# A change to a kernel

A Trainium2 kernel in raw Bass. Each change is traced through the code before it is run; then its result is given, and at the end why.

## The inputs

The reference program's inputs, by name, type and shape:

~~~text
x: float32 [16, 64, 256]
ctx_2048: float32 [16, 64, 256]
mask_BxS2_bk0: bool [16, 64]
g_xattn: float32 [2]
g_ffn: float32 [2]
L0_xattn_w: float32 [256]
L0_xattn_u: float32 [256]
L0_ffn_w_gate_up: float32 [2048, 256]
L0_ffn_w_proj: float32 [256, 1024]
L1_ffn_weight: float32 [256, 256]
L1_ffn_weight_scale: float32 []
L1_ffn_bias: float32 [256]
~~~

## The kernel

This version passes the check below. Parts that the changes do not touch are left out, as marked.

~~~python
from contextlib import ExitStack
import concourse.bass as bass
from concourse import mybir
from concourse.alu_op_type import AluOpType as ALU
ACT = mybir.ActivationFunctionType
AX_X = mybir.AxisListType.X
F32 = mybir.dt.float32
BF16 = mybir.dt.bfloat16
FP16 = mybir.dt.float16
U16 = mybir.dt.uint16
U8 = mybir.dt.uint8
P = 128
LN_EPS = 1e-5
RMS_EPS = 2.0 ** -23
GROUP = 64
SCALE_MIN = 1e-8
# ... lines 17 to 20 left out
FP8_LEAST_NORMAL = 2.0 ** -6
FP8_MAGIC = 1.5 * 2.0 ** 20
MASKED = 1e30
def gated_blocks(nc, x, ctx_in, mask, g_xattn, g_ffn, w_decay, u_bonus, w_gate_up, w_proj,
                 w_lin, w_lin_scale, b_lin, out):
    B, T, C = x.shape
    H = w_proj.shape[1]
    NTOK = B * T
    TILES = NTOK // P
    CHUNKS = 2
    TPC = TILES // CHUNKS
    CT = TPC * P
    BPC = B // CHUNKS
    CH = C // P
    HT = H // P
    RG = 4
    PAIRS = 6
    PARTS = [(0, TPC, 2), (TPC, TPC // 2, 4), (TPC + TPC // 2, TPC // 2, 6)]
    GU_PAIRS = 4
    assert (C, T, H, CT) == (256, 64, 1024, 512)
    with ExitStack() as ctx:
        def sb(name, shape, dt=F32):
            return ctx.enter_context(nc.sbuf_tensor(name, shape, dt))
        def sem(name):
            return ctx.enter_context(nc.semaphore(name))
        ps = ctx.enter_context(nc.psum_tensor("ps", [P, 8, 512], F32))
# ... lines 47 to 55 left out
        wscale = sb("wscale", [P, PAIRS, 1024], BF16)
        wmask = sb("wmask", [P, 2, 1024], BF16)
        wsign = sb("wsign", [P, 2, 1024], BF16)
        ident = sb("ident", [P, P])
# ... lines 60 to 76 left out
        tg = sb("tg", [P, 4])
# ... lines 78 to 80 left out
        GV = sb("GV", [P, CHUNKS * CH, BPC, T])
        SV = sb("SV", [P, CHUNKS * CH, CT])
        S1 = sb("S1", [P, CHUNKS * CH, CT])
# ... lines 84 to 97 left out
        hbuf = sb("hbuf", [P, 2, CT])
        sq = sb("sq", [P, 2, CT])
        sqsum = sb("sqsum", [P, CHUNKS, CT])
# ... lines 101 to 116 left out
        wls = sb("wls", [P, 1])
        wl = sb("wl", [P, CH, C])
        wl_parts = sb("wl_parts", [P, 3, CH, C], BF16)
        amax = sb("amax", [P, len(PARTS)])
        amax1 = sb("amax1", [P, 1])
        amax_all = sb("amax_all", [P, 1])
        fscale = sb("fscale", [P, 1])
        finv = sb("finv", [P, 1])
        hhi = wgu_raw.rearrange("p g r c -> p (g r c)").bitcast(FP16).rearrange("p (h j t) -> p h j t", h=CHUNKS, j=HT)
        hlo = GR.rearrange("p g k b t -> p (g k b t)").bitcast(FP16).rearrange("p (h j t) -> p h j t", h=CHUNKS, j=HT)
# ... lines 127 to 135 stand in the diff
        xq = wabs[:, 0:2, :]
        res = xs
        in_x = [sem("in_x0"), sem("in_x1")]
# ... lines 139 to 172 left out
        res_ready = [sem(f"res_ready{i}") for i in range(4)]
# ... lines 174 to 182 left out
        wsum_ps = sem("wsum_ps")
        wsc_raw = sem("wsc_raw")
        wsc_ready = sem("wsc_ready")
# ... lines 186 to 194 left out
        xnT_ps = sem("xnT_ps")
# ... lines 196 to 202 left out
        sq_ready = sem("sq_ready")
        hlo_ready = sem("hlo_ready")
        sqsum_ready = sem("sqsum_ready")
# ... lines 206 to 209 left out
        qT_ps = sem("qT_ps")
# ... lines 211 to 219 left out
        xn3T_ready = sem("xn3T_ready")
        amax_ready = sem("amax_ready")
        amax_done = sem("amax_done")
        wlT_ps = sem("wlT_ps")
# ... lines 224 to 232 stand in the diff
        out_t = out.rearrange("b t c -> (b t) c").rearrange("(i p) c -> p i c", p=P)
        wgu_t = w_gate_up.rearrange("(g r p) c -> g p r c", g=RG, p=P)
        wp_t = w_proj.rearrange("(d p) h -> p d h", p=P)
        wlin_t = w_lin.rearrange("(o p) i -> p o i", p=P)
# ... lines 237 to 242 stand in the diff
            for h in range(CHUNKS):
                sp.dma_start(xs[:, h * TPC:(h + 1) * TPC, :], x_t[:, h * TPC:(h + 1) * TPC, :]).then_inc(in_x[h], 16)
                if h == 0:
                    sp.dma_start(w_row[:, :], w_decay.rearrange("(a c) -> a c", a=1)).then_inc(in_cols, 16)
                    with nc.allow_non_contiguous_dma(reason="256 channel values onto the partitions"):
                        sp.dma_start(wcol[:, :], w_decay.rearrange("(c p) -> p c", p=P)).then_inc(in_cols, 16)
                        sp.dma_start(ucol[:, :], u_bonus.rearrange("(c p) -> p c", p=P)).then_inc(in_cols, 16)
                sp.dma_start(ctx_sb[:, h * TPC:(h + 1) * TPC, :], ctx_t[:, h * TPC:(h + 1) * TPC, :]).then_inc(in_ctx[h], 16)
                g = ROW_GROUPS[h]
                sp.dma_start(wgu_raw[:, g, :, :], wgu_t[g]).then_inc(in_wgu[g], 16)
            for g in ROW_GROUPS[2:]:
                sp.dma_start(wgu_raw[:, g, :, :], wgu_t[g]).then_inc(in_wgu[g], 16)
            sp.dma_start(wp_raw[:, :, :], wp_t).then_inc(in_wp, 16)
            sp.dma_start(wlin_raw[:, :, :], wlin_t).then_inc(in_wlin, 16)
            sp.dma_start(bias_bc[:, :], b_lin.partition_broadcast(P)).then_inc(in_bias, 16)
            for s in range(2):
                sp.dma_start(mask_u8[64 * s:64 * s + 64, :, :], mask_t[s].partition_broadcast(64)).then_inc(in_mask, 16)
            for k in range(4):
                sp.wait_ge(fin_ready, k + 1)
                sp.dma_start(out_t[:, 2 * k:2 * k + 2, :], res[:, 2 * k:2 * k + 2, :]).then_inc(out_done, 16)
            sp.wait_ge(out_done, 64)
        @block.gpsimd
        def _(pool):
            own = [0]
            def link(ins):
# ... lines 268 to 270 left out
            pool.memset(ident[:, :], 0.0).then_inc(ident_0, 1)
# ... lines 272 to 284 left out
            def power(stage, first, n, count):
                tiles = slice(first, first + n)
                pool.wait_ge(mv_ready[stage], count)
                link(pool.tensor_scalar(ve[:, stage, tiles], mv[:, stage, tiles, 1], LN_EPS, 1.0, ALU.add, ALU.mult))
                pool.tensor_tensor(rstd[:, stage, tiles], ve[:, stage, tiles], minus_half[:, 0:n],
                                   ALU.pow).then_inc(rstd_ready[stage], 1)
            def quant_there_0(p):
                b = p % 2
                pool.wait_ge(wsc_ready, p + 1)
                pool.wait_ge(wsum_ps, p + 1)
                if p >= 2:
                    pool.wait_ge(wq_ready, p - 1)
                pool.tensor_tensor(wmask[:, b, :], wscale[:, p, :], wabs[:, p, :], ALU.subtract).then_inc(wdiff_ready, 1)
            def quant_there_1(p):
# ... lines 299 to 301 left out
                pool.tensor_tensor(wmask[:, b, :], wmask[:, b, :], wsign[:, b, :], ALU.mult).then_inc(wmag_ready[1], 1)
            def wkv_products(k):
# ... lines 304 to 307 left out
                pool.tensor_tensor(GV[:, k, :, 1:T], Gs[:, k, :, 1:T], v[:, :, 0:T - 1], ALU.mult).then_inc(GV_ready, 1)
            def wkv_out(k):
                pool.wait_ge(Rv_ready, k + 1)
                pool.tensor_tensor(num[:, k, :, :], num[:, k, :, :], SV[:, k, :].rearrange("p (b t) -> p b t", t=T),
                                   ALU.add).then_inc(num_ready, 1)
                pool.wait_ge(num_ready, k + 1)
                pool.wait_ge(inv_ready, k + 1)
                pool.tensor_tensor(y[:, k, :], num[:, k, :, :].rearrange("p b t -> p (b t)"), den[:, k, :],
                                   ALU.mult).then_inc(y_ready, 1)
# ... lines 317 to 319 left out
            for c in range(CH):
                pool.tensor_scalar(dec[:, c, :], dec[:, c, :], decay[:, c:c + 1], 0.0, ALU.mult,
                                   ALU.add).then_inc(dec_ready, 1)
            power(0, TPC, TPC, 2)
            wkv_products(0)
            wkv_products(1)
# ... lines 326 to 333 stand in the diff
            pool.partition_all_reduce(gmax_all[:, :], gmax[:, :], P, bass.bass_isa.ReduceOp.max).then_inc(gmax_done, 1)
            quant_there_0(3)
            quant_there_1(3)
            pool.wait_ge(in_mask, 32)
            link(pool.tensor_scalar(mask_f[:, :, :], mask_u8[:, :, :], 1.0, 0.0, ALU.mult, ALU.add))
            pool.memset(E[:, :, :], 0.0)
            pool.tensor_scalar(mask_add[:, :, :], mask_f[:, :, :], -1.0, MASKED, ALU.add, ALU.mult).then_inc(const_ready, 1)
# ... lines 341 to 343 left out
            def weight_part(n):
                if n == 0:
                    pool.wait_ge(wl_f, 1)
                    ins = pool.tensor_scalar(wl_parts[:, 0, :, :], wl[:, :, :], 1.0, 0.0, ALU.mult, ALU.add)
                elif n == 1:
                    ins = pool.tensor_tensor(wl_res[:, 0, :, :], wl[:, :, :], wl_parts[:, 0, :, :], ALU.subtract)
                elif n == 2:
                    ins = pool.tensor_scalar(wl_parts[:, 1, :, :], wl_res[:, 0, :, :], 1.0, 0.0, ALU.mult, ALU.add)
                else:
                    ins = pool.tensor_tensor(wl_parts[:, 2, :, :], wl_res[:, 0, :, :], wl_parts[:, 1, :, :], ALU.subtract)
                ins.then_inc(wl_ready, 1)
            def sum_squares(h):
# ... lines 356 to 378 stand in the diff
                pool.tensor_tensor(rinv[:, h, :], msq[:, h, :], minus_half[:, :], ALU.pow).then_inc(rinv_ready, 1)
            def add_bias(q):
                first, n, _ = PARTS[q]
                pool.wait_ge(xn_ready[3], q + 1)
                for i in range(first, first + n):
                    ins = pool.tensor_tensor(res[:, i, :], res[:, i, :], bias_g[:, :], ALU.add)
                ins.then_inc(resb_ready, 1)
            def part_power(stage, q):
                power(stage, PARTS[q][0], PARTS[q][1], q + 1)
            sum_squares(0)
            sum_squares(1)
            rms_power(1)
            part_power(2, 1)
            part_power(2, 2)
# ... lines 393 to 403 stand in the diff
            act.dma_start(gates[:, 2:4], g_ffn.partition_broadcast(P)).then_inc(in_gates, 16)
            act.dma_start(wls[:, :], w_lin_scale.partition_broadcast(P)).then_inc(in_wls, 16)
            act.wait_ge(in_gates, 32)
            act.activation(tg[:, :], gates[:, :], ACT.Tanh).then_inc(tg_ready, 1)
# ... lines 408 to 410 left out
            def front_values(h):
                for c in range(CH):
                    act.wait_ge(vT_ready, CH * h + c + 1)
                    act.activation(ctxT[:, c, h * CT:(h + 1) * CT], ps[:, 2 + c, :], ACT.Copy).then_inc(ctxT_ready, 1)
# ... lines 415 to 423 left out
            def invert(k):
                act.wait_ge(den_ready, k + 1)
                act.activation(den[:, k, :], den[:, k, :], ACT.Ln).then_inc(ln_den, 1)
                act.wait_ge(ln_den, k + 1)
                act.activation(den[:, k, :], den[:, k, :], ACT.Exp, scale=-1.0).then_inc(inv_ready, 1)
            def weights_in(p):
                act.wait_ge(wT_ps, p + 1)
                act.activation(wT[:, p, :], ps[:, 4:6, :].rearrange("p a b -> p (a b)"), ACT.Copy).then_inc(wT_ready, 1)
            def scales_in(p):
                act.wait_ge(wsum_ps, p + 1)
                act.activation(wscale[:, p, :], ps[:, 6:8, :].rearrange("p a b -> p (a b)"), ACT.Copy,
                               scale=1.0 / GROUP).then_inc(wsc_raw, 1)
            def xn_high(h):
                for c in range(CH):
                    act.wait_ge(xnT_ps, CH * h + c + 1)
                    act.activation(xhi[:, h, c, :], ps[:, 2 + c, :], ACT.Copy).then_inc(xhi_ready, 1)
# ... lines 440 to 462 stand in the diff
                b = n % 2
                act.wait_ge(gate_ps, n + 1)
                if n >= 2:
                    act.wait_ge(h_ready, n - 1)
                act.activation(sil[:, b, :], ps[:, 4 + 2 * b, :], ACT.Silu).then_inc(sil_ready, 1)
            def ffn_back(n):
# ... lines 469 to 477 stand in the diff
            def q_in(q):
                cols, n, bank = columns(q)
                for c in range(CH):
                    act.wait_ge(qT_ps, CH * q + c + 1)
                    act.activation(qT[:, c, cols], ps[:, bank + c, 0:n], ACT.Copy).then_inc(qT_ready, 1)
            for n in range(CHUNKS * HT):
# ... lines 484 to 492 stand in the diff
            def softmax_exp(q):
                first, n, _ = PARTS[q]
                act.wait_ge(scs_ready, q + 1)
# ... lines 496 to 499 left out
            def attn_in(q):
                cols, n, bank = columns(q)
                act.wait_ge(ET_ps, q + 1)
                act.activation(ET[:, cols], ps[:, bank + 1, 0:n], ACT.Copy).then_inc(ET_ready, 1)
            def xn3_in(q):
                cols, n, bank = columns(q)
                for c in range(CH):
                    act.wait_ge(xn3T_ps, CH * q + c + 1)
                    act.activation(xn3T[:, c, cols], ps[:, bank + c, 0:n], ACT.Copy).then_inc(xn3T_ready, 1)
# ... lines 509 to 513 left out
            softmax_exp(2)
            xn3_in(0)
            attn_in(1)
# ... lines 517 to 522 stand in the diff
                pe.wait_ge(in_ctx[h], 16)
                for c in range(CH):
                    if h > 0:
                        pe.wait_ge(ctxT_ready, CH * (h - 1) + c + 1)
                    for i in range(TPC):
                        t = pe.transpose(ps[:, 2 + c, i * P:(i + 1) * P],
                                         ctx_sb[:, h * TPC + i, c * P:(c + 1) * P], ident[:, :])
# ... lines 530 to 545 left out
            def weight_transposes(p):
# ... lines 547 to 553 left out
                for a in range(2):
                    for i in range(4):
                        if p < GU_PAIRS:
                            src = wgu_raw[:, g, i, a * P:(a + 1) * P]
                        else:
                            ht = 4 * (p - GU_PAIRS) + 2 * a + i // 2
                            src = wp_raw[:, i % 2, ht * P:(ht + 1) * P]
                        t = pe.transpose(ps[:, 4 + a, i * P:(i + 1) * P], src, ident[:, :])
# ... lines 562 to 569 stand in the diff
                mm.then_inc(wsum_ps, 1)
            def scale_picks():
                pe.wait_ge(wsc_ready, GU_PAIRS)
                pe.wait_ge(wT_ready, PAIRS)
                for p in range(GU_PAIRS):
                    for q in range(8):
                        n = 2 * (8 * (2 * (p % 2) + p // 2) + q)
                        mm = pe.matmul(ps[:, 5, n:n + 2], wscale[:, p, q * P:(q + 1) * P], group_pick[:, :],
                                       start=True, stop=True)
                mm.then_inc(gmax_ps, 1)
            def y_back(h):
                bank = 2 * h
                pe.wait_ge(y_ready, CH * (h + 1))
                if h == 0:
                    pe.wait_ge(R_ready, CHUNKS * CH)
                else:
                    pe.wait_ge(wl_f, 1)
                for i in range(TPC):
                    for c in range(CH):
                        o = (i % 2) * C + c * P
                        t = pe.transpose(ps[:, bank + i // 2, o:o + P], y[:, CH * h + c, i * P:(i + 1) * P], ident[:, :])
                    if i % 2:
                        t.then_inc(yT_ready, 1)
            def channel_major(stage, count, first, n, bank, ready):
                pe.wait_ge(xn_ready[stage], count)
                for c in range(CH):
                    for i in range(n):
                        t = pe.transpose(ps[:, bank + c, i * P:(i + 1) * P], xn[:, first + i, c * P:(c + 1) * P],
                                         ident[:, :])
                    t.then_inc(ready, 1)
            def gate_up(n):
# ... lines 601 to 619 left out
            def project(h, j):
                if h == 0 and j == 0:
                    pe.wait_ge(wq_ready, PAIRS)
                if h > 0 and j == 0:
                    pe.wait_ge(res_ready[2], 1)
                pe.wait_ge(hlo_ready, h * HT + j + 1)
                wp = wT[:, GU_PAIRS + j // 4, (j % 4) * C:(j % 4 + 1) * C]
                for i in range(TPC):
                    o = (i % 2) * C
                    for part, first in ((hhi, True), (hlo, False)):
                        mm = pe.matmul(ps[:, i // 2, o:o + C], part[:, h, j, i * P:(i + 1) * P], wp,
                                       start=(first and j == 0 and i % 2 == 0), stop=(not first and j == HT - 1),
                                       skip_group_check=True)
                if j == HT - 1:
                    mm.then_inc(proj_ps, 1)
            def square_sums(h):
                bank = (2, 4)[h]
                pe.wait_ge(sqsum_ready, HT * (h + 1))
# ... lines 638 to 641 left out
            def scores(q):
                first, n, bank = PARTS[q]
                pe.wait_ge(qT_ready, CH * (q + 1))
                for i in range(n):
                    for s in range(2):
                        r = (first + i) * P + 64 * s
                        for c in range(CH):
                            mm = pe.matmul(ps[64 * s:64 * s + 64, bank, i * T:(i + 1) * T],
                                           qT[:, c, r:r + 64], ctxT[:, c, r:r + 64],
                                           start=(c == 0), stop=(c == CH - 1))
                mm.then_inc(sc_ps, 1)
# ... lines 653 to 658 left out
            def attend(q):
                first, n, bank = PARTS[q]
                pe.wait_ge(sc_read, q + 1)
                pe.wait_ge(ET_ready, q + 1)
                for i in range(n):
                    o = (i % 2) * C
                    mm = pe.matmul(ps[:, bank + i // 2, o:o + C], ET[:, (first + i) * P:(first + i + 1) * P],
                                   ctx_sb[:, first + i, :], start=True, stop=True)
                mm.then_inc(att_ps, 1)
            def linear_weight():
                pe.wait_ge(in_wlin, 16)
                for c in range(CH):
                    for o in range(2):
# ... lines 672 to 677 stand in the diff
            front_values(0)
# ... lines 679 to 739 stand in the diff
            channel_major(2, 3, *PARTS[2], qT_ps)
            scores(1)
            scores(2)
            pe.wait_ge(res_ready[3], 1)
            channel_major(3, 1, *PARTS[0], xn3T_ps)
            probs_back(1)
# ... lines 746 to 765 stand in the diff
            own = [0]
            def step(ins):
                own[0] += 1
                ins.then_inc(own_v, 1)
                return own[0]
            def after(count):
                dve.wait_ge(own_v, count)
            flat = "p b t -> p (b t)"
            def ln_stats(stage, first, n):
                last = None
                for i in range(first, first + n):
                    now = step(dve.bn_stats(stats[:, i, :], res[:, i, :]))
                    if i > first:
                        after(last)
                        step(dve.bn_aggr(mv[:, stage, i - 1, :], stats[:, i - 1, :]))
                    last = now
                after(last)
                dve.bn_aggr(mv[:, stage, first + n - 1, :], stats[:, first + n - 1, :]).then_inc(mv_ready[stage], 1)
            def ln_apply(stage, first, n, count):
                dve.wait_ge(mv_ready[stage], count)
                dve.wait_ge(rstd_ready[stage], count)
                for i in range(first, first + n):
                    ins = dve.tensor_scalar(xn[:, i, :], res[:, i, :], mv[:, stage, i, 0:1], rstd[:, stage, i:i + 1],
                                            ALU.subtract, ALU.mult)
                ins.then_inc(xn_ready[stage], 1)
# ... lines 791 to 797 left out
            def wkv_denominator(k, s1):
                after(s1)
                dve.wait_ge(R_ready, k + 1)
                dve.scalar_tensor_tensor(out=den[:, k, :], in0=R[:, k, :, :].rearrange(flat), scalar=WEIGHT_CAP,
                                         in1=S1[:, k, :], op0=ALU.min, op1=ALU.add).then_inc(den_ready, 1)
            def wkv_values(k):
# ... lines 804 to 809 left out
                dve.scalar_tensor_tensor(out=num[:, k, :, :].rearrange(flat), in0=R[:, k, :, :].rearrange(flat),
                                         scalar=WEIGHT_CAP, in1=ctxT[:, c, h * CT:(h + 1) * CT], op0=ALU.min,
                                         op1=ALU.mult).then_inc(Rv_ready, 1)
# ... lines 813 to 815 left out
            def residual(stage, first, n, bank, coef, count):
                for i in range(n):
                    o = (i % 2) * C
                    ins = dve.scalar_tensor_tensor(out=res[:, first + i, :], in0=ps[:, bank + i // 2, o:o + C],
                                                   scalar=coef(first + i), in1=res[:, first + i, :],
                                                   op0=ALU.mult, op1=ALU.add)
                ins.then_inc(res_ready[stage], 1)
                dve.wait_ge(res_ready[stage], count)
            def mix_out(h):
                dve.wait_ge(tg_ready, 1)
                dve.wait_ge(yT_ready, 2 * h + 2)
                residual(1, h * TPC, TPC, 2 * h, lambda i: tg[:, 0:1], h + 1)
            def weights_abs(p):
                dve.wait_ge(wT_ready, p + 1)
# ... lines 830 to 837 stand in the diff
                dve.tensor_scalar(wsign[:, b, :].bitcast(U16), wT[:, p, :].bitcast(U16), 0x8000, None,
                                  ALU.bitwise_and).then_inc(wsign_ready, 1)
                dve.wait_ge(wsign_ready, p + 1)
                dve.tensor_tensor(wT[:, p, :].bitcast(U16), wmask[:, b, :].bitcast(U16), wsign[:, b, :].bitcast(U16),
                                  ALU.bitwise_or).then_inc(wq_ready, 1)
            def quant_mask(p):
                b = p % 2
                dve.wait_ge(wdiff_ready, POOL_PAIRS.index(p) + 1)
                dve.tensor_tensor(wsign[:, b, :], wmask[:, b, :], wabs[:, p, :], ALU.is_lt).then_inc(wmask_ready, 1)
            def quant_here(p):
                b = p % 2
                dve.wait_ge(wsc_ready, p + 1)
                dve.wait_ge(wsum_ps, p + 1)
# ... lines 851 to 856 left out
                dve.tensor_tensor(wmask[:, b, :], wmask[:, b, :], wsign[:, b, :], ALU.mult).then_inc(wmag_ready[0], 1)
            def xn_low(h):
                for c in range(CH):
                    dve.wait_ge(xhi_ready, CH * h + c + 1)
                    dve.tensor_tensor(xlo[:, h, c, :], ps[:, 2 + c, :], xhi[:, h, c, :], ALU.subtract).then_inc(xlo_ready, 1)
            def ffn_mul(n):
# ... lines 863 to 865 left out
                if n >= 2:
                    dve.wait_ge(sq_ready, n - 1)
                    dve.wait_ge(hlo_ready, n - 1)
                dve.scalar_tensor_tensor(out=hbuf[:, b, :], in0=ps[:, 5 + 2 * b, :], scalar=pscale[:, 0:1],
                                         in1=sil[:, b, :], op0=ALU.mult, op1=ALU.mult).then_inc(h_ready, 1)
            def ffn_low(n):
                h, j, b = n // HT, n % HT, n % 2
                dve.wait_ge(hhi_ready, n + 1)
                dve.tensor_tensor(hlo[:, h, j, :], hbuf[:, b, :], hhi[:, h, j, :], ALU.subtract).then_inc(hlo_ready, 1)
            def mean_square(h):
                dve.wait_ge(msq_ps, h + 1)
                dve.tensor_scalar(msq[:, h, :], ps[:, (2, 4)[h], 0:TPC], 1.0 / H, rms_eps[:, 0:1], ALU.mult,
                                  ALU.add).then_inc(msq_ready, 1)
            def ffn_coef(h):
                dve.wait_ge(rinv_ready, h + 1)
                after(step(dve.tensor_scalar(rcoef[:, h, :], rinv[:, h, :], tg[:, 2:3], None, ALU.mult)))
# ... lines 882 to 885 left out
            def softmax_in(q):
# ... lines 887 to 895 left out
                dve.tensor_tensor(scs[:, tiles, :], sc[:, tiles, :], smax[:, tiles].unsqueeze(2).broadcast_to([P, n, T]),
                                  ALU.subtract).then_inc(scs_ready, 1)
            def softmax_out(q):
                tiles = slice(PARTS[q][0], PARTS[q][0] + PARTS[q][1])
                dve.wait_ge(E_ready, 2 * (q + 1))
                after(step(dve.tensor_reduce(ssum[:, tiles], E[:, tiles, :], AX_X, ALU.add)))
                after(step(dve.reciprocal(sinv[:, tiles], ssum[:, tiles])))
                after(step(dve.scalar_tensor_tensor(out=scoef[:, tiles], in0=sinv[:, tiles], scalar=tg[:, 1:2],
                                                    in1=valid[:, tiles], op0=ALU.mult, op1=ALU.mult)))
# ... lines 905 to 928 left out
            def power_of_two():
                dve.wait_ge(gmax_done, 1)
                after(step(dve.tensor_tensor(prod[:, :], gmax_all[:, 0:1], gmax_all[:, 1:2], ALU.mult)))
                after(step(dve.tensor_scalar(pexp[:, :].bitcast(mybir.dt.uint32), prod[:, :].bitcast(mybir.dt.uint32),
                                             0x7F800000, None, ALU.bitwise_and)))
                after(step(dve.reciprocal(prod[:, :], pexp[:, :])))
                after(step(dve.tensor_scalar(pscale[:, :], prod[:, :], 0.25, None, ALU.mult)))
                dve.tensor_scalar(rms_eps[:, :], pscale[:, :], pscale[:, 0:1], RMS_EPS, ALU.mult, ALU.mult)
# ... lines 937 to 944 stand in the diff
            dve.wait_ge(in_cols, 48)
            n1 = step(dve.tensor_scalar(guard[:, :], wcol[:, :], 0.0, None, ALU.max))
            dve.tensor_scalar(decay_in[:, :], wcol[:, :], 0.0, None, ALU.min).then_inc(cols_ready, 1)
            dve.tensor_scalar(ngrow[:, :], w_row[:, :], -1.0, 0.0, ALU.mult, ALU.min).then_inc(guard_rows, 1)
            dve.wait_ge(guard_rows, 1)
            dve.tensor_copy(ngparts[:, 0, :], ngrow[:, :]).then_inc(guard_rows, 1)
            after(n1)
            dve.tensor_tensor(bonus[:, :], ucol[:, :], guard[:, :], ALU.add)
            dve.wait_ge(guard_rows, 2)
            dve.tensor_tensor(ngres[:, :], ngrow[:, :], ngparts[:, 0, :], ALU.subtract).then_inc(guard_rows, 1)
# ... lines 955 to 957 left out
            dve.tensor_tensor(ngparts[:, 2, :], ngres[:, :], ngparts[:, 1, :], ALU.subtract).then_inc(guard_rows, 1)
            dve.wait_ge(in_x[1], 16)
            ln_stats(0, TPC, TPC)
# ... lines 961 to 1034 stand in the diff
            part_stats(2, 2)
            attn_out(0)
            part_apply(2, 1)
# ... lines 1038 to 1046 left out
            softmax_out(2)
# ... lines 1048 to 1050 left out
            greatest(1)
            part_apply(3, 2)
            after(greatest(2))
# ... lines 1054 to 1089 stand in the diff
def kernel(**inputs):
    import numpy as _np
    import concourse.bacc as _bacc
# ... lines 1093 to 1102 left out
    for i, (shape, dtype) in enumerate(_OUTS):
# ... lines 1104 to 1109 left out
~~~

## The check

Each version is built for the chip and then run in the instruction-level simulator with its race detector on. The run must end, and the outputs must be finite and agree with the reference within bounds. A version can fail by a data race, a semaphore race, a deadlock, NaN or inf, wrong values, a read of memory that it has not written, or a refusal by the build. The simulator fills memory that was never written with NaN and refuses most reads of bytes that still belong to an earlier tile.

## Change 1, to the kernel above

~~~diff
--- before.py
+++ after.py
@@ -127,9 +127,10 @@
         qT = S1.rearrange("p (a b) t -> p a (b t)", a=CH)
         ET = wp_raw[:, 0, :]
         wl_res = wp_raw[:, 1, :].rearrange("p (a c o) -> p a c o", a=2, c=CH)
-        xqb, xqe = (wmask[:, n, :].rearrange("p (k t) -> p k t", k=2) for n in range(2))
-        xqm = wsign[:, 0, :].rearrange("p (k t) -> p k t", k=2)
-        xqt = GV[:, 0:2, :, :].rearrange("p k b t -> p k (b t)")
+        xqe = wmask.rearrange("p b (k t) -> p (b k) t", k=2)
+        xqm = wsign.rearrange("p b (k t) -> p (b k) t", k=2)
+        xqt = GV.rearrange("p k b t -> p k (b t)")
+        squares = [sq[:, 0, :], sq[:, 1, :], S1[:, 1, :], S1[:, 3, :]]
         num = GV
         y = SV
         xn3T = den.rearrange("p (a b) t -> p a (b t)", a=CH)
@@ -224,9 +225,12 @@
         wl_f = sem("wl_f")
         wl_ready = sem("wl_ready")
         resb_ready = sem("resb_ready")
-        xq_ready = sem("xq_ready")
+        xq_ready = [sem("xq_ready_dve"), sem("xq_ready_pool")]
         lin_ps = sem("lin_ps")
         fin_ready = sem("fin_ready")
+        finv_ready = sem("finv_ready")
+        xqb_ready = sem("xqb_ready")
+        xqt_ready = sem("xqt_ready")
         out_done = sem("out_done")
         x_t = x.rearrange("b t c -> (b t) c").rearrange("(i p) c -> p i c", p=P)
         ctx_t = ctx_in.rearrange("b t c -> (b t) c").rearrange("(i p) c -> p i c", p=P)
@@ -237,6 +241,16 @@
         mask_t = mask.rearrange("(i two) m -> two i m", two=2)
         ROW_GROUPS = [0, 2, 1, 3]
         POOL_PAIRS = (1, 3)
+        def act_scales(p):
+            return p + 1 if p == 0 else p
+        def by_half(a):
+            return a.rearrange("p (c t) -> p c t", c=CH)
+        def xqt_block(k):
+            return by_half(xqt[:, k, :])
+        def xqm_block(k):
+            return by_half(xqm[:, k, :])
+        def xq_block(k):
+            return xq[:, :, 2 * k * P:2 * (k + 1) * P]
         block = ctx.enter_context(nc.Block())
         @block.sync
         def _(sp):
@@ -326,8 +340,8 @@
             wkv_out(0)
             wkv_out(1)
             quant_there_0(1)
+            power(1, 0, TPC, 1)
             wkv_products(2)
-            power(1, 0, TPC, 1)
             quant_there_1(1)
             wkv_products(3)
             pool.wait_ge(gmax_ready, 1)
@@ -356,23 +370,23 @@
                 for j in range(HT):
                     pool.wait_ge(sq_ready, h * HT + j + 1)
                     if j == 0:
-                        pool.tensor_scalar(sqsum[:, h, :], sq[:, 0, :], 1.0, 0.0, ALU.mult, ALU.add).then_inc(sqsum_ready, 1)
+                        pool.tensor_scalar(sqsum[:, h, :], squares[0], 1.0, 0.0, ALU.mult, ALU.add).then_inc(sqsum_ready, 1)
                     else:
                         pool.wait_ge(sqsum_ready, h * HT + j)
-                        pool.tensor_tensor(sqsum[:, h, :], sqsum[:, h, :], sq[:, j % 2, :], ALU.add).then_inc(sqsum_ready, 1)
+                        pool.tensor_tensor(sqsum[:, h, :], sqsum[:, h, :], squares[j % 4], ALU.add).then_inc(sqsum_ready, 1)
                     if h == 0 and j == 0:
                         wkv_out(2)
                     if h == 0 and j == 1:
                         wkv_out(3)
-                    if h == 0 and j == 4:
+                    if h == 0 and j == 2:
                         power(1, TPC, TPC, 2)
                     if h == 0 and j >= 4:
                         if j > 4:
                             pool.wait_ge(wl_ready, j - 4)
                         weight_part(j - 4)
-                    if h == 1 and j == 0:
+                    if h == 1 and j == 1:
                         rms_power(0)
-                    if h == 1 and j == 1:
+                    if h == 1 and j == 2:
                         power(2, 0, TPC, 1)
             def rms_power(h):
                 pool.wait_ge(msq_ready, h + 1)
@@ -393,11 +407,13 @@
             part_power(3, 0)
             add_bias(0)
             part_power(3, 1)
+            add_bias(1)
             part_power(3, 2)
             pool.wait_ge(amax_ready, 1)
             pool.partition_all_reduce(amax_all[:, :], amax1[:, :], P, bass.bass_isa.ReduceOp.max).then_inc(amax_done, 1)
-            add_bias(1)
             add_bias(2)
+            pool.wait_ge(xqt_ready, 2)
+            pool.tensor_tensor(xq_block(1), xqt_block(1), xqm_block(1), ALU.subtract).then_inc(xq_ready[1], 1)
         @block.scalar
         def _(act):
             act.dma_start(gates[:, 0:2], g_xattn.partition_broadcast(P)).then_inc(in_gates, 16)
@@ -440,23 +456,22 @@
             front_values(0)
             weights_in(0)
             front_keys(0)
+            weights_in(1)
             scales_in(0)
             invert(0)
-            weights_in(1)
             front_values(1)
             front_keys(1)
+            weights_in(2)
             invert(1)
-            scales_in(1)
-            weights_in(2)
+            weights_in(3)
             scales_in(2)
-            weights_in(3)
+            weights_in(4)
             scales_in(3)
-            weights_in(4)
+            weights_in(5)
             scales_in(4)
-            weights_in(5)
+            invert(2)
             scales_in(5)
             xn_high(0)
-            invert(2)
             invert(3)
             act.preload_act_table_set("silu_and_others")
             def ffn_front(n):
@@ -469,9 +484,9 @@
                 h, j, b = n // HT, n % HT, n % 2
                 act.wait_ge(h_ready, n + 1)
                 act.activation(hhi[:, h, j, :], hbuf[:, b, :], ACT.Copy).then_inc(hhi_ready, 1)
-                if n >= 2:
-                    act.wait_ge(sqsum_ready, n - 1)
-                act.activation(sq[:, b, :], hbuf[:, b, :], ACT.Square).then_inc(sq_ready, 1)
+                if n >= 4:
+                    act.wait_ge(sqsum_ready, n - 3)
+                act.activation(squares[n % 4], hbuf[:, b, :], ACT.Square).then_inc(sq_ready, 1)
             def columns(q):
                 first, n, bank = PARTS[q]
                 return slice(first * P, (first + n) * P), n * P, bank
@@ -484,9 +499,9 @@
                 ffn_front(n)
                 if n >= 1:
                     ffn_back(n - 1)
-                if n == 7:
+                if n == 6:
                     xn_high(1)
-                if n == HT + 4:
+                if n == HT + 5:
                     q_in(0)
             act.preload_act_table_set("natural_log_exp_and_others")
             ffn_back(CHUNKS * HT - 1)
@@ -517,6 +532,14 @@
             attn_in(2)
             xn3_in(1)
             xn3_in(2)
+            act.wait_ge(xn3T_ready, len(PARTS) * CH)
+            act.wait_ge(finv_ready, 1)
+            for k in range(4):
+                act.activation(by_half(xqe[:, k, :]), xn3T[:, :, 2 * k * P:2 * (k + 1) * P], ACT.Copy,
+                               scale=finv[:, 0:1]).then_inc(xqb_ready, 1)
+            for k in range(4):
+                act.wait_ge(lin_ps, k + 1)
+                act.activation(res[:, 2 * k:2 * k + 2, :].rearrange("p i c -> p (i c)"), ps[:, k, :], ACT.Copy).then_inc(fin_ready, 1)
         @block.tensor
         def _(pe):
             def front_values(h):
@@ -562,8 +585,10 @@
                 t.then_inc(wT_ps, 1)
             def weight_sums(p):
                 pe.wait_ge(wabs_ready, p + 1)
-                if p > 0:
-                    pe.wait_ge(wsc_raw, p)
+                if p == 2:
+                    pe.wait_ge(wsc_ready, 2)
+                elif p > 0:
+                    pe.wait_ge(wsc_raw, act_scales(p - 1))
                 for a in range(2):
                     mm = pe.matmul(ps[:, 6 + a, :], group_ones[:, :], wabs[:, p, a * 512:(a + 1) * 512],
                                    start=True, stop=True)
@@ -672,6 +697,11 @@
                         t = pe.transpose(ps[:, 3, c * C + o * P:c * C + (o + 1) * P],
                                          wlin_raw[:, o, c * P:(c + 1) * P], ident[:, :])
                 t.then_inc(wlT_ps, 1)
+            def residual_back(k, count):
+                pe.wait_ge(resb_ready, count)
+                for i in range(2):
+                    pe.matmul(ps[:, k, i * C:(i + 1) * C], ident[:, :], res[:, 2 * k + i, :],
+                              start=(i == 0), stop=False, skip_group_check=True)
             pe.wait_ge(ident_ready, 1)
             for _ in range(WARM_UP):
                 pe.transpose(ps[:, 7, 0:P], ident[:, :], ident[:, :])
@@ -679,61 +709,62 @@
             weight_transposes(0)
             front_keys(0)
             pe.wait_ge(group_ready, 1)
+            weight_transposes(1)
             weight_sums(0)
-            weight_transposes(1)
             front_values(1)
             front_keys(1)
+            weight_transposes(2)
             weight_sums(1)
-            weight_transposes(2)
+            y_back(0)
+            weight_transposes(3)
             weight_sums(2)
-            weight_transposes(3)
-            y_back(0)
+            weight_transposes(4)
             weight_sums(3)
-            weight_transposes(4)
+            weight_transposes(5)
             weight_sums(4)
-            weight_transposes(5)
             weight_sums(5)
             scale_picks()
             channel_major(1, 1, 0, TPC, 2, xnT_ps)
-            for n in range(6):
+            gate_up(0)
+            linear_weight()
+            for n in range(1, 5):
                 gate_up(n)
-                if n == 2:
-                    linear_weight()
             y_back(1)
+            gate_up(5)
             gate_up(6)
+            pe.wait_ge(res_ready[1], 2)
+            channel_major(1, 2, TPC, TPC, 2, xnT_ps)
             project(0, 0)
             project(0, 1)
             gate_up(7)
             project(0, 2)
             project(0, 3)
             project(0, 4)
+            gate_up(HT)
             project(0, 5)
-            pe.wait_ge(res_ready[1], 2)
-            channel_major(1, 2, TPC, TPC, 2, xnT_ps)
-            gate_up(HT)
             project(0, 6)
+            gate_up(HT + 1)
             project(0, 7)
-            gate_up(HT + 1)
             square_sums(0)
             gate_up(HT + 2)
             gate_up(HT + 3)
-            channel_major(2, 1, *PARTS[0], qT_ps)
             gate_up(HT + 4)
             project(1, 0)
             project(1, 1)
-            scores(0)
             gate_up(HT + 5)
+            channel_major(2, 1, *PARTS[0], qT_ps)
             project(1, 2)
             project(1, 3)
             gate_up(HT + 6)
+            scores(0)
             project(1, 4)
             gate_up(HT + 7)
+            project(1, 5)
+            project(1, 6)
             probs_back(0)
-            project(1, 5)
-            attend(0)
-            project(1, 6)
             project(1, 7)
             square_sums(1)
+            attend(0)
             pe.wait_ge(msq_ready, 2)
             pe.wait_ge(h_ready, 2 * HT)
             channel_major(2, 2, *PARTS[1], qT_ps)
@@ -746,20 +777,26 @@
             attend(1)
             probs_back(2)
             attend(2)
+            pe.wait_ge(res_ready[2], len(PARTS))
+            residual_back(0, 1)
+            residual_back(1, 1)
             pe.wait_ge(res_ready[3], 2)
             channel_major(3, 2, *PARTS[1], xn3T_ps)
+            pe.wait_ge(xn3T_ready, CH)
+            residual_back(2, 2)
             pe.wait_ge(res_ready[3], 3)
             channel_major(3, 3, *PARTS[2], xn3T_ps)
+            residual_back(3, 3)
             pe.wait_ge(wl_ready, 4)
             for k in range(4):
-                pe.wait_ge(xq_ready, k + 1)
+                pe.wait_ge(xq_ready[k == 1], 1 if k < 2 else k)
                 for i in range(2):
                     n = 2 * k + i
                     for c in range(CH):
                         for part in range(3):
                             mm = pe.matmul(ps[:, k, i * C:(i + 1) * C], xq[:, c, n * P:(n + 1) * P],
-                                           wl_parts[:, part, c, :], start=(c == 0 and part == 0),
-                                           stop=(c == CH - 1 and part == 2))
+                                           wl_parts[:, part, c, :], start=False, stop=(c == CH - 1 and part == 2),
+                                           skip_group_check=True)
                 mm.then_inc(lin_ps, 1)
         @block.vector
         def _(dve):
@@ -830,8 +867,12 @@
                 dve.tensor_scalar(wabs[:, p, :].bitcast(U16), wT[:, p, :].bitcast(U16), 0x7FFF, None,
                                   ALU.bitwise_and).then_inc(wabs_ready, 1)
             def weights_clip(p):
-                dve.wait_ge(wsc_raw, p + 1)
+                dve.wait_ge(wsc_raw, act_scales(p))
                 dve.tensor_scalar(wscale[:, p, :], wscale[:, p, :], SCALE_MIN, None, ALU.max).then_inc(wsc_ready, 1)
+            def weights_scale(p):
+                dve.wait_ge(wsum_ps, p + 1)
+                dve.tensor_scalar(wscale[:, p, :], ps[:, 6:8, :].rearrange("p a b -> p (a b)"), 1.0 / GROUP, SCALE_MIN,
+                                  ALU.mult, ALU.max).then_inc(wsc_ready, 1)
             def quant_sign(p):
                 b = p % 2
                 dve.wait_ge(wmag_ready[p in POOL_PAIRS], sum((q in POOL_PAIRS) == (p in POOL_PAIRS) for q in range(p + 1)))
@@ -937,8 +978,8 @@
             def linear_weight():
                 dve.wait_ge(wlT_ps, 1)
                 dve.wait_ge(in_wls, 16)
-                dve.tensor_scalar(wl[:, :, :].rearrange("p c o -> p (c o)"), ps[:, 3, :], wls[:, 0:1], None,
-                                  ALU.mult).then_inc(wl_f, 1)
+                dve.tensor_scalar(wl[:, :, :].rearrange("p c o -> p (c o)"), ps[:, 3, :], wls[:, 0:1], tg[:, 3:4],
+                                  ALU.mult, ALU.mult).then_inc(wl_f, 1)
             dve.wait_ge(in_x[0], 16)
             ln_stats(0, 0, TPC)
             ln_apply(0, 0, TPC, 1)
@@ -961,74 +1002,76 @@
             weights_abs(0)
             ln_apply(0, TPC, TPC, 2)
             wkv(0)
+            weights_abs(1)
             weights_clip(0)
-            weights_abs(1)
             wkv(1)
-            weights_clip(1)
             weights_abs(2)
+            weights_scale(1)
             quant_here(0)
+            mix_out(0)
+            weights_abs(3)
             weights_clip(2)
-            weights_abs(3)
+            ln_stats(1, 0, TPC)
             quant_mask(1)
+            weights_abs(4)
+            weights_clip(3)
             wkv_denominator(2, wkv_weights(2))
-            mix_out(0)
-            ln_stats(1, 0, TPC)
+            weights_abs(5)
+            weights_clip(4)
             quant_sign(0)
-            weights_clip(3)
-            weights_abs(4)
-            weights_clip(4)
-            weights_abs(5)
             ln_apply(1, 0, TPC, 1)
+            weights_clip(5)
             wkv_denominator(3, wkv_weights(3))
-            weights_clip(5)
             gate_up_bound()
+            xn_low(0)
             quant_sign(1)
+            power_of_two()
+            quant_mask(3)
             quant_here(2)
-            xn_low(0)
-            power_of_two()
             for n in range(CHUNKS * HT):
                 ffn_mul(n)
                 if n >= 1:
                     ffn_low(n - 1)
                 if n == 0:
-                    quant_mask(3)
                     quant_sign(2)
                     wkv_values(2)
                 if n == 1:
+                    linear_weight()
                     wkv_values(3)
+                    quant_sign(3)
                 if n == 2:
                     quant_here(4)
                 if n == 3:
-                    linear_weight()
-                    quant_sign(3)
+                    mix_out(1)
+                    ln_stats(1, TPC, TPC)
+                if n == 4:
                     quant_sign(4)
-                if n == 4:
                     quant_here(5)
                 if n == 5:
+                    ln_apply(1, TPC, TPC, 2)
                     quant_sign(5)
-                    mix_out(1)
-                    ln_stats(1, TPC, TPC)
                 if n == 6:
-                    ln_apply(1, TPC, TPC, 2)
-                if n == 7:
                     xn_low(1)
                 if n == HT:
                     dve.wait_ge(const_ready, 2)
                     dve.tensor_reduce(valid[:, :], mask_f[:, :, :], AX_X, ALU.max)
-                if n == HT + 1:
+                if n == HT + 2:
                     mean_square(0)
+                if n == HT + 3:
                     ffn_coef(0)
                     ffn_out(0)
-                if n == HT + 2:
                     part_stats(2, 0)
-                if n == HT + 3:
+                if n == HT + 4:
                     part_apply(2, 0)
-                if n == HT + 5:
+                if n == HT + 6:
                     softmax_in(0)
             ffn_low(CHUNKS * HT - 1)
             softmax_out(0)
             mean_square(1)
             ffn_coef(1)
+            mean_square(1)
+            ffn_coef(1)
+            softmax_out(0)
             ffn_out(1)
             part_stats(2, 1)
             ffn_out(2)
@@ -1054,36 +1097,28 @@
             dve.tensor_reduce(amax1[:, :], amax[:, :], AX_X, ALU.max).then_inc(amax_ready, 1)
             dve.wait_ge(amax_done, 1)
             after(step(dve.tensor_scalar(fscale[:, :], amax_all[:, :], 1.0 / FP8_MAX, FP8_SCALE_MIN, ALU.mult, ALU.max)))
-            after(step(dve.reciprocal(finv[:, :], fscale[:, :])))
+            dve.reciprocal(finv[:, :], fscale[:, :]).then_inc(finv_ready, 1)
+            dve.wait_ge(finv_ready, 1)
             dve.wait_ge(xn3T_ready, len(PARTS) * CH)
-            done = {}
-            for k in range(4 + 1):
-                if k < 4:
-                    b = k % 2
-                    src = xn3T[:, :, 2 * k * P:2 * (k + 1) * P]
-                    shape = "p (c t) -> p c t"
-                    n = step(dve.tensor_scalar(xqb[:, b, :].rearrange(shape, c=CH), src, finv[:, 0:1], None, ALU.mult))
-                    after(n)
-                    n = step(dve.tensor_scalar(xqe[:, b, :].bitcast(U16), xqb[:, b, :].bitcast(U16), 0x7F80, None,
-                                               ALU.bitwise_and))
-                    after(n)
-                    n = step(dve.tensor_scalar(xqm[:, b, :], xqe[:, b, :], FP8_LEAST_NORMAL, FP8_MAGIC, ALU.max, ALU.mult))
-                    after(n)
-                    done[k] = step(dve.scalar_tensor_tensor(out=xqt[:, b, :].rearrange(shape, c=CH), in0=src,
-                                                            scalar=finv[:, 0:1],
-                                                            in1=xqm[:, b, :].rearrange(shape, c=CH),
-                                                            op0=ALU.mult, op1=ALU.add))
-                    after(done[k])
-                    dve.tensor_tensor(xq[:, :, 2 * k * P:2 * (k + 1) * P], xqt[:, b, :].rearrange(shape, c=CH),
-                                      xqm[:, b, :].rearrange(shape, c=CH), ALU.subtract).then_inc(xq_ready, 1)
-                if k >= 1:
-                    m = k - 1
-                    dve.wait_ge(lin_ps, m + 1)
-                    dve.wait_ge(resb_ready, max(m, 1))
-                    dve.scalar_tensor_tensor(out=res[:, 2 * m:2 * m + 2, :].rearrange("p i c -> p (i c)"),
-                                             in0=ps[:, m, :], scalar=tg[:, 3:4],
-                                             in1=res[:, 2 * m:2 * m + 2, :].rearrange("p i c -> p (i c)"),
-                                             op0=ALU.mult, op1=ALU.add).then_inc(fin_ready, 1)
+            def exponent(k):
+                dve.wait_ge(xqb_ready, k + 1)
+                return step(dve.tensor_scalar(xqe[:, k, :].bitcast(U16), xqe[:, k, :].bitcast(U16), 0x7F80, None,
+                                              ALU.bitwise_and))
+            def rounder(k, e):
+                after(e)
+                return step(dve.tensor_scalar(xqm[:, k, :], xqe[:, k, :], FP8_LEAST_NORMAL, FP8_MAGIC, ALU.max, ALU.mult))
+            m = rounder(0, exponent(0))
+            for k in range(4):
+                e = exponent(k + 1) if k < 3 else None
+                after(m)
+                dve.scalar_tensor_tensor(out=xqt_block(k), in0=xn3T[:, :, 2 * k * P:2 * (k + 1) * P],
+                                         scalar=finv[:, 0:1], in1=xqm_block(k), op0=ALU.mult,
+                                         op1=ALU.add).then_inc(xqt_ready, 1)
+                if k < 3:
+                    m = rounder(k + 1, e)
+                if k != 1:
+                    dve.wait_ge(xqt_ready, k + 1)
+                    dve.tensor_tensor(xq_block(k), xqt_block(k), xqm_block(k), ALU.subtract).then_inc(xq_ready[0], 1)
 _INS = ['x', 'ctx_2048', 'mask_BxS2_bk0', 'g_xattn', 'g_ffn', 'L0_xattn_w', 'L0_xattn_u', 'L0_ffn_w_gate_up',
         'L0_ffn_w_proj', 'L1_ffn_weight', 'L1_ffn_weight_scale', 'L1_ffn_bias']
 _OUTS = [((16, 64, 256), 'float32')]
~~~

### Trace

1. Hunks in order.
- Views: `xqe`, `xqm`, `xqt` become four blocks over `wmask`, `wsign`, `GV`; `squares` adds `S1[:, 1, :]`, `S1[:, 3, :]`.
- Semaphores: `xq_ready` split in two; `finv_ready`, `xqb_ready`, `xqt_ready` new.
- Helpers `act_scales`, `xq_block` and others.
- Pool: reorders; `squares[j % 4]`; block 1 subtract.
- ACT: `scales_in(1)` dropped; wait `sqsum_ready >= n - 3`; writes `xqe`; copies banks 0..3 into `res`.
- PE: `weight_sums` waits; `residual_back` into banks 0..3; reorders; final matmuls `start=False`.
- DVE: `weights_scale`; `tg[:, 3:4]` folded into `wl`; reorders; second `mean_square(1)`, `ffn_coef(1)`, `softmax_out(0)`; new quantising loop.

2. Do the `wsc_raw` counts still match? ACT runs `scales_in` for p = 0, 2, 3, 4, 5, giving values 1..5. `act_scales` gives 1, 2, 3, 4, 5 for those p, so `weights_clip` waits correctly. `weight_sums(1)` waits `wsc_raw >= 1`; p = 3 waits 2; p = 5 waits 4. `weight_sums(2)` waits `wsc_ready >= 2`. DVE order is clip(0), `weights_scale(1)`, clip(2), so value 2 is the read of banks 6:8 for pair 1. The overwrite of those banks is held by that wait.

3. The tail of the DVE stream now reads: `ffn_low(15)`, `softmax_out(0)`, `mean_square(1)`, `ffn_coef(1)`, `mean_square(1)`, `ffn_coef(1)`, `softmax_out(0)`, `ffn_out(1)`. The first three calls after `ffn_low` are context lines; the diff adds a second copy and removes none. `msq_ready` goes 1 (h = 0), 2 (first h = 1), 3 (repeat).

4. Does the doubled order deadlock? The first `softmax_out(0)` waits `E_ready >= 2`, from ACT `softmax_exp(0)`, which follows `ffn_back(15)` and needs `scs_ready >= 1` from `softmax_in(0)` at n = 14. `ffn_back(15)` needs `h_ready >= 16` and `sqsum_ready >= 12`, both produced without the DVE tail. `mean_square(1)` waits `msq_ps >= 2` from `square_sums(1)`. PE has `probs_back(0)` before it; its waits are left out. The passing order also put `probs_back(0)` before `square_sums(1)`, and DVE has already done `softmax_out(0)` by then, so no printed wait closes a cycle.

5. The repeated `mean_square(1)` reads `ps[:, 4, 0:TPC]`, since `(2, 4)[1]` is 4. Who writes bank 4 next? PE: `square_sums(1)`, `attend(0)` (banks 2, 3), `pe.wait_ge(msq_ready, 2)`, `pe.wait_ge(h_ready, 2 * HT)`, then `channel_major(2, 2, *PARTS[1], qT_ps)`. `PARTS[1]` is (4, 2, 4), so it transposes into banks 4 and 5. `msq_ready >= 2` covers only the first read. `channel_major` also waits `xn_ready[2] >= 2`, which comes from `part_apply(2, 1)`, after `ffn_out(1)` on DVE. Between the repeat and that stand `after(step(...))` waits on later DVE instructions. So the bank 4 overwrite comes after the repeat through `xn_ready[2]`, and this suspicion closes.

6. The repeat also writes `msq[:, 1, :]`. Pool reads it in `rms_power(1)`: `pool.wait_ge(msq_ready, 2)`, then `pool.tensor_tensor(rinv[:, h, :], msq[:, h, :], minus_half...)` with `.then_inc(rinv_ready, 1)`. The first `ffn_coef(1)` has `dve.wait_ge(rinv_ready, 2)` ahead of the repeat, so Pool's read is complete before the rewrite. No second Pool read follows. The rewrite holds the same value, as bank 4 is unchanged. The second `ffn_coef(1)` rewrites `rcoef` after the first's `after(step(...))`. The second `softmax_out(0)` rewrites `ssum`, `sinv`, `scoef` for tiles 0..3, each step waited; `attn_out(0)` reads `scoef` later. The accesses are ordered.

7. Is the extra increment harmless for the waits? `pe.wait_ge(msq_ready, 2)` can be evaluated at value 2 or 3. The third increment completes after the second: it follows `rinv_ready >= 2`, which follows the second. The threshold 2 is therefore always crossed by the same increment. Closed.

8. `squares[2]`, `squares[3]` alias `S1`. ACT writes `S1[:, 1, :]` first at `ffn_back(2)` and `S1[:, 3, :]` at `ffn_back(3)`. `wkv_denominator(3, ...)` reads `S1[:, 3, :]` on DVE before the loop; `ffn_back(3)` waits `h_ready >= 4` from later DVE work, with waited steps between. Closed for that reader.

9. `qT = S1.rearrange("p (a b) t -> p a (b t)", a=CH)` gives `qT[:, 0, 0:512] = S1[:, 0]`, `qT[:, 0, 512:1024] = S1[:, 1]`, `qT[:, 1, 0:512] = S1[:, 2]`, `qT[:, 1, 512:1024] = S1[:, 3]`. `q_in(0)` writes columns 0:512, clear of the squares. `q_in(1)` writes columns 512:768, in `S1[:, 1]` and `S1[:, 3]`. It waits `qT_ps >= 3`, from `channel_major(2, 2)`, after `square_sums(1)` waited `sqsum_ready >= 16`. Pool's last reads (n = 14, 15) are complete by then.

10. Slot reuse of `squares`: n = 4 writes slot 0 after `sqsum_ready >= 1`; n = 15 writes slot 3 after 12, the read of n = 11. With HT = 8, `j % 4` equals `n % 4`. Correct.

11. PE reorder on banks 2, 3. `linear_weight` writes bank 3 right after `gate_up(0)`. Bank 3 held `xnT` for c = 1, read by `xn_high(0)` and `xn_low(0)`; `gate_up(0)` consumes `xhi`, `xlo`, its waits being left out. `y_back(1)` waits `wl_f`. `channel_major(1, 2)` waits `res_ready[1] >= 2`. `square_sums(0)` in bank 2 follows `gate_up(8)`; `channel_major(2, 1)` waits `xn_ready[2] >= 1`, after `mean_square(0)`. `project(0, 0)` into banks 0, 1 follows `mix_out(0)` through `xn_ready[1]`.

12. `residual_back` and the accumulation. Each k opens bank k with `start=(i == 0)`. By the Trainium skill, "PSUM — Partial Sum Buffer", a first matmul clears the written-bits of the whole bank; a later one overwrites where they are clear and adds where set. So i = 1 overwrites columns 256:512, and the final matmuls add onto both halves. Banks 0, 1 are guarded by `res_ready[2] >= 3`. Bank 2 waits `xn3T_ready >= 2`, which covers banks 2 and 3 of part 0. Tile counts: `resb_ready` 1 for tiles 0..3, 2 for 4..5, 3 for 6..7. The fp32 identity matmul passes `res` through, within a rounding not stated for this path.

13. Quantising loop. `xq_ready[0]` counts k = 0, 2, 3 as 1, 2, 3; PE waits 1, then `xq_ready[1] >= 1`, then 2, 3. Pool waits `xqt_ready >= 2`, which follows `after(m)` on `xqm[:, 1]`. ACT writes `xqe` after `finv_ready`, long after the last `wmask` use. ACT's copy into `res` waits `lin_ps`, after PE's read of `res`. `tg` was waited in `mix_out(0)`; both pointer scalars are F32.

14. `wmask[:, 0]` and `wsign[:, 0]`: order is here(0), sign(0), here(2), sign(2), here(4), sign(4). Slot 1: `quant_there_0(3)` waits `wq_ready >= 2`, which is sign(1); `quant_mask(3)` waits `wdiff_ready >= 2`; sign(3) precedes here(5). `wq_ready` still counts 0..5 in order.

15. Weighing. No printed line gives a certain fault. The riskiest new accesses are the repeated read of bank 4 and rewrite of `msq`, closed by `xn_ready[2] >= 2` and `dve.wait_ge(rinv_ready, 2)`. The wide reorder leans on waits that are left out, so a race remains possible. The forecast is a pass.

Verdict before the run: it passes the check (chance of passing: 62 in 100).

### Result

The version passed the check.

## Why change 1 passed

A near version failed with a data race:

~~~text
PsumBankConflict: PSUM bank conflict (core 0): Activation READ(ps) and the earlier DVE READ(ps) both use PSUM bank 3, partitions 0-31, and nothing orders them: the earlier instruction is DVE instruction #285 and engine Activation is only synchronized with DVE instructions through #284.
Prior Instruction I-1847 : DVE TensorCopy wait:S[lin_ps]>=4 out=[dt.float32@xs_set+1792:[[2048, 128], [1, 256]]] in=[dt.float32@ps_set+1792:[[4096, 128], [1, 256]]]  update:S[last_ready]++1
[cut]
~~~

From that version to this one:

~~~diff
--- before.py
+++ after.py
@@ -229,5 +229,4 @@
         lin_ps = sem("lin_ps")
         fin_ready = sem("fin_ready")
-        last_ready = sem("last_ready")
         finv_ready = sem("finv_ready")
         xqb_ready = sem("xqb_ready")
@@ -275,6 +274,4 @@
             for k in range(4):
                 sp.wait_ge(fin_ready, k + 1)
-                if k == 3:
-                    sp.wait_ge(last_ready, 1)
                 sp.dma_start(out_t[:, 2 * k:2 * k + 2, :], res[:, 2 * k:2 * k + 2, :]).then_inc(out_done, 16)
             sp.wait_ge(out_done, 64)
@@ -543,7 +540,5 @@
             for k in range(4):
                 act.wait_ge(lin_ps, k + 1)
-                n = 1 if k == 3 else 2
-                act.activation(res[:, 2 * k:2 * k + n, :].rearrange("p i c -> p (i c)"), ps[:, k, 0:n * C],
-                               ACT.Copy).then_inc(fin_ready, 1)
+                act.activation(res[:, 2 * k:2 * k + 2, :].rearrange("p i c -> p (i c)"), ps[:, k, :], ACT.Copy).then_inc(fin_ready, 1)
         @block.tensor
         def _(pe):
@@ -1125,6 +1120,4 @@
                     dve.wait_ge(xqt_ready, k + 1)
                     dve.tensor_tensor(xq_block(k), xqt_block(k), xqm_block(k), ALU.subtract).then_inc(xq_ready[0], 1)
-            dve.wait_ge(lin_ps, 4)
-            dve.tensor_copy(res[:, TILES - 1, :], ps[:, 3, C:2 * C]).then_inc(last_ready, 1)
 _INS = ['x', 'ctx_2048', 'mask_BxS2_bk0', 'g_xattn', 'g_ffn', 'L0_xattn_w', 'L0_xattn_u', 'L0_ffn_w_gate_up',
         'L0_ffn_w_proj', 'L1_ffn_weight', 'L1_ffn_weight_scale', 'L1_ffn_bias']
~~~

The easiest place to break was the evacuation of PSUM banks 0..3 after the final matmuls, which the change moves from DVE to ACT. Here each bank has one reader: `act.wait_ge(lin_ps, k + 1)`, then one copy of the whole `ps[:, k, :]` into `res`. The wait places the read after the matmul that carries `then_inc(lin_ps, 1)`, and DVE's last instructions touch SBUF only.

The near version split bank 3 by columns. With `n = 1 if k == 3 else 2`, ACT read columns 0:256, while `dve.tensor_copy(res[:, TILES - 1, :], ps[:, 3, C:2 * C])` read columns 256:512. Both waited for `lin_ps` at 4, and neither waited for the other. The message names that copy: I-1847, wait `S[lin_ps]>=4`, offset 1792 = 3 × 512 + 256, update `last_ready`. The ACT instruction is cut, but it follows a read that waited for `lin_ps` at 4, and the k = 3 copy is the only ACT read of bank 3 left by then.

The rule comes from the Trainium skill, "PSUM — Partial Sum Buffer", and the message agrees: two engines must not touch one bank and quadrant unordered, even two reads on disjoint columns. On trn2, when the two overlap in time, that raises a collision error and the reads mostly return wrong data. The kernel before the change also read each bank whole, from DVE alone. Nothing was run on a chip.

The trace in hindsight. The pass was reached without testing the place where the near version broke: step 13 checks ACT's copy against PE through `lin_ps`, but never asks whether a second engine reads banks 0..3 then. Steps 5 and 6 closed the repeated `mean_square(1)` soundly, and step 12 the accumulation. Steps 4 and 11 rested on left-out waits of `probs_back` and `gate_up`; step 5 on the left-out body of `part_apply`. The run settles, for the simulator only, the possible race from the reorder (step 15) and the rounding of the fp32 identity matmul (step 12).

To carry over. When a change moves or splits a PSUM evacuation between ScalarE and VectorE, list the readers of each bank and quadrant: a shared wait on the matmul's semaphore does not order the two readers, and disjoint columns do not separate them.
